# A change to a kernel

A Trainium2 kernel in raw Bass. Each change is traced through the code before it is run; then its result is given, and at the end why.

## The inputs

From the reference program:

~~~python
kernel_name = 'mk_decoder_preln_d1_seqx_r8_1adec1'
~~~

The reference program's inputs, by name, type and shape:

~~~text
x: float32 [16, 100, 128]
ctx_1024: float32 [16, 1444, 128]
mask_BxSxS2_bk1: bool [16, 100, 1444]
L0_attn_WQ: float32 [128, 128]
L0_attn_WK: float32 [128, 128]
L0_attn_WV: float32 [128, 128]
L0_xattn_W_Q: float32 [1024, 128]
L0_xattn_b_Q: float32 [1024]
L0_xattn_W_K: float32 [1024, 128]
L0_xattn_b_K: float32 [1024]
L0_xattn_W_V: float32 [1024, 128]
L0_xattn_b_V: float32 [1024]
L0_xattn_W_out: float32 [128, 1024]
L0_xattn_b_out: float32 [128]
L0_ffn_Wg: float32 [128, 16]
L0_ffn_W1: float32 [16, 128, 256]
L0_ffn_b1: float32 [16, 256]
L0_ffn_W11: float32 [16, 128, 256]
L0_ffn_b11: float32 [16, 256]
L0_ffn_W2: float32 [16, 256, 128]
L0_ffn_b2: float32 [16, 128]
L0_ffn_Ws1: float32 [128, 512]
L0_ffn_bs1: float32 [512]
L0_ffn_Ws11: float32 [128, 512]
L0_ffn_bs11: float32 [512]
L0_ffn_Ws2: float32 [512, 128]
L0_ffn_bs2: float32 [128]
~~~

## The kernel

This version passes the check below. Parts that the changes do not touch are left out, as marked.

~~~python
from contextlib import ExitStack
import concourse.bass as bass
from concourse import mybir
F32 = mybir.dt.float32
F32R = mybir.dt.float32r
U8 = mybir.dt.uint8
U32, I32 = mybir.dt.uint32, mybir.dt.int32
ALU = mybir.AluOpType
ACT = mybir.ActivationFunctionType
AX = mybir.AxisListType
NB, S, D = 16, 100, 128
SK = 1444
H, DK = 16, 64
NE, HID = 16, 256
# ... lines 15 to 21 left out
CB = 4
# ... lines 23 to 26 left out
STACK = 3 * LASTK
CW = 362
SKP = 4 * CW
PW = SKP + STACK
FT = 12
# ... lines 32 to 37 stand in the diff
STEPS = [(g, k) for g in range(NG) for k in range(0, KT, KPB[g])]
NSTEP = len(STEPS)
PSLOTS = 6
TSLOTS = 4
MSLOTS = 3
QROUNDS = H // 2
PREP = 3 + QROUNDS
def tiles_of(g):
    return [2 * g, 2 * g + 1] + ([FT] if g == NG - 1 else [])
def rows_of(t):
    return 128 if t < FT else HALF
# ... lines 49 to 52 left out
def period():
# ... lines 54 to 56 left out
    total, at, out = sum(cost), 0.0, []
    for c, (kind, db, j) in zip(cost, steps):
        out.append(((at + c / 2) / total, kind, db, j))
        at += c
    for n in range(2 * NT):
        out.append(((n + 0.5) / (2 * NT), "score", 0, n))
    out.append((0.41, "project", -1, 0))
    for r, at in enumerate((0.453, 0.493, 0.534, 0.588, 0.621, 0.701, 0.728, 0.774, 0.861, 0.888, 0.941)):
        out.append((at, "prep", 1, r))
# ... lines 66 to 76 left out
def shared_banks():
    rounds, groups = {}, {}
    last, current = ("prep", 0, PREP - 1), None
    for turn in range(2):
        for _, kind, db, j in ORDER:
# ... lines 82 to 90 left out
        last, current = (last[0], last[1] - 1, last[2]), (current[0], current[1] - 1)
    return rounds, groups
ROUNDS, GROUPS = shared_banks()
def later(items):
    out = []
    for at, kind, db, j in items:
        out.append((at - LENGTH, kind, db - 1, j) if at >= LENGTH else (at, kind, db, j))
# ... lines 98 to 100 left out
    for n, kind, db, j in ORDER:
# ... lines 102 to 112 left out
    for n, kind, db, j in ORDER:
# ... lines 114 to 126 left out
def pool_order():
    out = []
    for n, kind, db, j in ORDER:
        if kind == "score" and j % 2 == 0:
            t = j // 2 + 1
            out.append((n + 0.5, "bias", db if t < NT else db + 1, t % NT))
        if kind == "score" and j % 2:
            out.append((n + 4.6, "norm", db, j // 2))
        elif kind == "prep" and j >= 3:
            out.append((n + 1.6, "prep", db, j))
# ... lines 137 to 147 stand in the diff
            Wg, W1, b1, W11, b11, W2, b2, Ws1, bs1, Ws11, bs11, Ws2, bs2, out):
    with ExitStack() as whole:
        def psum_banks(n, name):
            return whole.enter_context(nc.psum_tensor(name, [128, n, 512], F32))
        def keep(name, shape, dt=F32):
            return whole.enter_context(nc.sbuf_tensor(name, shape, dt))
        banks = psum_banks(8, "banks")
# ... lines 155 to 162 left out
        with ExitStack() as attentions:
            def held(name, shape, dt=F32):
                return attentions.enter_context(nc.sbuf_tensor(name, shape, dt))
            A_hi, A_lo = held("A_hi", [128, H, D], F32R), held("A_lo", [128, H, D], F32R)
            VO = held("VO", [128, H, 2, D], F32R)
            u = held("u", [128, H])
            c_all = held("c_all", [128, NB, NT])
            nat = held("nat", [128, KT, D])
            nat_in = attentions.enter_context(nc.semaphore("nat_in"))
            self_attention(nc, x, wq_s, wk_s, wv_s, W_Q, b_Q, W_K, b_K, W_V, b_V, W_out, b_out,
                           banks, ident, A_hi, A_lo, VO, u, c_all,
                           x1_dram, n2hi_dram, n2lo_dram, ctx_in, nat, nat_in, xs_dram, xs_zeroed)
            cross_attention(nc, ctx_in, mask, banks, ident, A_hi, A_lo, VO, u, c_all,
                            x1_dram, n2hi_dram, n2lo_dram, x2_dram, nat, nat_in)
        experts(nc, Wg, W1, b1, W11, b11, W2, b2, Ws1, bs1, Ws11, bs11, Ws2, bs2,
                banks, ident, x2_dram, xs_dram, yk_dram, xs_zeroed, out)
class Chain:
    def __init__(self, engine, sem):
        self.engine, self.sem, self.count = engine, sem, 0
    def __call__(self, ins):
        ins.then_inc(self.sem, 1)
        self.count += 1
        self.engine.wait_ge(self.sem, self.count)
def load_ctx(sp, nat, ctx_b, nat_in):
    sp.dma_start(nat[:, 0:KT - 1, :], ctx_b[0:(KT - 1) * 128, :].rearrange("(t p) d -> p t d", p=128))\
        .then_inc(nat_in, 16)
    for n in range(3):
        sp.dma_start(nat[n * LASTK:(n + 1) * LASTK, KT - 1, :], ctx_b[(KT - 1) * 128:SK, :]).then_inc(nat_in, 16)
def self_attention(nc, x, wq_s, wk_s, wv_s, W_Q, b_Q, W_K, b_K, W_V, b_V, W_out, b_out,
                   banks, ident, A_hi, A_lo, VO, u, c_all,
                   x1_dram, n2hi_dram, n2lo_dram, ctx_in, nat, nat_in, xs_dram, xs_zeroed):
    with ExitStack() as ctx:
        def sb(name, shape, dt=F32):
            return ctx.enter_context(nc.sbuf_tensor(name, shape, dt))
        def sem(name):
            return ctx.enter_context(nc.semaphore(name))
# ... lines 199 to 210 left out
        wQ, wK, wV = sb("wQ", [DK, H, D]), sb("wK", [DK, H, D]), sb("wV", [DK, H, D])
        wo = sb("wo", [D, H * DK])
        woT = sb("woT", [DK, H, D])
        bQ, bK, bV = sb("bQ", [DK, H]), sb("bK", [DK, H]), sb("bV", [DK, H])
        bo = sb("bo", [1, D])
        bVrep = sb("bVrep", [DK, H, S])
        bb = sb("bb", [DK, H])
        bbrep = sb("bbrep", [DK, QR, H])
        ones = sb("ones", [DK, S])
        wpad = sb("wpad", [128, 2 * 128 - H])
# ... lines 221 to 243 left out
        def cols(c):
            return slice(c * CB * S, (c + 1) * CB * S)
        def chunk(t, c):
            return t[:, c * CB:(c + 1) * CB, :]
        def bank(n, rows=128, width=512, a=None):
            p = banks[0:rows, n, 0:width]
            return p if a is None else p.rearrange("p (a n) -> p a n", a=a)
# ... lines 251 to 253 left out
        with nc.Block() as block:
            @block.sync
            def _(sp):
# ... lines 257 to 262 left out
                load_ctx(sp, nat, ctx_in[0], nat_in)
# ... lines 264 to 276 left out
            def _(pool):
# ... lines 278 to 291 left out
                pool.tensor_copy(bbrep[:, :, :], bb[:, :].unsqueeze(1).to_broadcast([DK, QR, H]))\
                    .then_inc(bias_made, 1)
                pool.wait_ge(wv_in, 16 * 4)
                pool.tensor_copy(bVrep[:, :, :], bV[:, :].unsqueeze(2).to_broadcast([DK, H, S]))\
# ... lines 296 to 302 left out
            def _(act):
# ... lines 304 to 317 left out
                for c in range(NC):
                    act.wait_ge(xT_ready, c + 1)
                    act.copy(xnT[:, cols(c)], bank(c, width=CB * S)).then_inc(xT_copied, 1)
# ... lines 321 to 328 left out
                for c in range(NC):
                    act.wait_ge(q_ready, c + 1)
                    act.copy(qT[:, cols(c)], bank(c, width=CB * S)).then_inc(q_copied, 1)
                for c in range(NC):
                    act.wait_ge(v_ready, c + 1)
                    act.copy(chunk(v, c), bank(c, S, a=CB)).then_inc(v_copied, 1)
# ... lines 335 to 337 left out
                for c in range(NC):
                    act.wait_ge(pT_ready, c + 1)
                    act.copy(chunk(prT, c), bank(c, S, CB * S, a=CB)).then_inc(pT_copied, 1)
                for c in range(NC):
                    std(NC + c)
                for c in range(NC):
                    act.wait_ge(nT_ready, c + 1)
                    act.copy(n2hi[:, cols(c)], bank(c, width=CB * S)).then_inc(nT_hi, 1)
            @block.vector
            def _(dve):
                link = Chain(dve, dve_chain)
                def norm(c, n):
                    cs = slice(c * CB, (c + 1) * CB)
# ... lines 351 to 359 left out
                def scale(c, n):
                    cs = slice(c * CB, (c + 1) * CB)
# ... lines 362 to 376 left out
                dve.tensor_copy(kcol[:, :], bank(wbank(R_SMALL))[:, 2 * H:2 * H + 1]).then_inc(w_done, 1)
# ... lines 378 to 380 left out
                for n in range(4):
                    dve.wait_ge(w_hi, n + 1)
                    dve.scalar_tensor_tensor(A_lo[:, 4 * n:4 * n + 4, :], bank(wbank(R_A + n), a=4), 0.125,
                                             A_hi[:, 4 * n:4 * n + 4, :].bitcast(F32), ALU.mult, ALU.subtract)\
                        .then_inc(w_done, 1)
                for n in range(4):
                    dve.wait_ge(w_hi, 4 + n + 1)
                    dve.tensor_tensor(VO[:, 4 * n:4 * n + 4, 1, :], bank(wbank(R_VO + n), a=4),
                                      VO[:, 4 * n:4 * n + 4, 0, :].bitcast(F32), ALU.subtract).then_inc(w_done, 1)
# ... lines 390 to 394 left out
                for c in range(NC):
                    cs = slice(c * CB, (c + 1) * CB)
# ... lines 397 to 399 left out
                    link(dve.tensor_reduce(rmax[:, cs], chunk(pr, c), AX.X, ALU.max))
                    dve.tensor_tensor(chunk(pr, c), chunk(pr, c),
                                      rmax[:, cs].unsqueeze(2).to_broadcast([S, CB, S]), ALU.subtract)\
                        .then_inc(s_shifted, 1)
                for c in range(NC):
                    cs = slice(c * CB, (c + 1) * CB)
                    dve.wait_ge(s_exp, c + 1)
                    link(dve.tensor_reduce(rsum[:, cs], chunk(pr, c), AX.X, ALU.add))
                    link(dve.reciprocal(rinv[:, cs], rsum[:, cs]))
                for c in range(NC):
                    dve.wait_ge(o_ready, c + 1)
                    for n in range(CB):
                        b = c * CB + n
                        last = dve.scalar_tensor_tensor(xt[:, b, :], bank(4 + c, S, a=CB)[:, n, :], rinv[:, b:b + 1],
                                                        xt[:, b, :], ALU.mult, ALU.add)
# ... lines 415 to 419 left out
                for c in range(NC):
                    dve.tensor_tensor(chunk(xt, c), chunk(xt, c),
                                      const_row[:, :].unsqueeze(1).to_broadcast([S, CB, D]), ALU.add)\
                        .then_inc(x1_ready, 1)
                for c in range(NC):
                    dve.wait_ge(nT_hi, c + 1)
                    dve.tensor_tensor(n2lo[:, cols(c)], bank(c, width=CB * S), n2hi[:, cols(c)].bitcast(F32),
                                      ALU.subtract).then_inc(nT_lo, 1)
                dve.wait_ge(w_ready, R_C + 1)
                dve.tensor_scalar(c_all[:, :, 0:FT], bank(4, width=NB * FT, a=NB), kcol[:, 0:1], 0.125,
                                  ALU.add, ALU.mult)
                link(dve.tensor_scalar(c_all[:, :, FT:NT], bank(5, width=NB, a=NB), kcol[:, 0:1], 0.125,
                                       ALU.add, ALU.mult))
            @block.tensor
            def _(pe):
# ... lines 435 to 442 left out
                for h in range(H):
                    pe.matmul(small[:, h:h + 1], wK[:, h, :], bQ[:, h:h + 1], start=True, stop=True)
                    pe.matmul(small[:, H + h:H + h + 1], wQ[:, h, :], bK[:, h:h + 1], start=True, stop=True)
                pe.matmul(small[:, 2 * H:2 * H + 1], bbrep[:, :, :].rearrange("j q h -> j (q h)"), ones[:, 0:1],
# ... lines 447 to 477 left out
                for h in range(H):
# ... lines 479 to 526 left out
                def c_rows(dst, first, n, step, offsets):
                    for part, xs in enumerate((n2hi, n2lo)):
                        xv = xs[:, :].bitcast(F32).rearrange("p (b q) -> p b q", b=NB)
                        for j in offsets:
                            xj = xv[:, :, first + j:first + j + step * (n - 1) + 1:step]
                            last = pe.matmul(dst, wpad[:, 128 - H - H * j:256 - H - H * j], xj,
                                             start=(part == 0 and j == 0), stop=(part == 1 and j == offsets[-1]))
                    return last
                c_rows(bank(4, width=NB * FT, a=NB), 0, FT, QR, range(QR))
                c_rows(bank(5, width=NB, a=NB), FT * QR, 1, 1, range(S - FT * QR)).then_inc(w_ready, 1)
def cross_attention(nc, ctx_in, mask, banks, ident, A_hi, A_lo, VO, u, c_all,
                    x1_dram, n2hi_dram, n2lo_dram, x2_dram, nat, nat_in):
    with ExitStack() as ctx:
        def sb(name, shape, dt=F32):
            return ctx.enter_context(nc.sbuf_tensor(name, shape, dt))
        def sem(name):
            return ctx.enter_context(nc.semaphore(name))
        def pair(name, shape, dt=F32):
# ... lines 545 to 551 stand in the diff
        masks = [sb(f"mask{i}", [128, SK], U8) for i in range(MSLOTS)]
        mask_half = sb("mask_half", [HALF, SK], U8)
        bias = pair("bias", [128, SKP])
        probs = [sb(f"probs{i}", [128, PW]) for i in range(PSLOTS)]
# ... lines 556 to 558 left out
        oT_hi, oT_lo = sb("oT_hi", [128, S * H], F32R), sb("oT_lo", [128, S * H], F32R)
        c_cur = pair("c_cur", [128, NT])
        nmax = sb("nmax", [128, 2, PSLOTS + 1])
        rsum = sb("row_sum", [128, PSLOTS + 1])
# ... lines 563 to 569 stand in the diff
        mask_half_in = sem("mask_half_in")
        c_here = sem("c_here")
        ctx_split = sem("ctx_split")
        ctx_hi_made = sem("ctx_hi_made")
        bias_ready = sem("bias_ready")
        scores_ready, scores_taken = sem("scores_ready"), sem("scores_taken")
        exp_done, recip_done, probs_ready = sem("exp_done"), sem("recip_done"), sem("probs_ready")
        turned, turned_hi, turned_lo = sem("turned"), sem("turned_hi"), sem("turned_lo")
        values_done = sem("values_done")
# ... lines 579 to 584 stand in the diff
        S_BANK, T_BANK, O_BANK = 0, 4, 6
        def out_bank(g):
            return O_BANK + g % 2
# ... lines 588 to 593 stand in the diff
            return (NSTEP * b_odd + j) % TSLOTS
        def slot(t):
            return t % PSLOTS if t < FT else PSLOTS
        def prob(t):
            return probs[t % PSLOTS] if t < FT else probs_half
        def known(b):
            return isinstance(b, int)
        def here(b, db):
            return not known(b) or 0 <= b + db < NB
        def wait(engine, sem, b, per, plus):
            if not known(b) or b * per + plus > 0:
                engine.wait_ge(sem, at(b, per, plus))
        def periods(engine, emit):
            for b in range(-1, NB + 1):
                emit(b, b % 2)
# ... lines 609 to 624 stand in the diff
                    x_b = x1_dram[b] if known(b) else x1_dram[bass.ds(b, 1)].rearrange("a k d -> (a k) d")
                    sp.dma_start(x1[odd][:, :], x_b).then_inc(x1_in[odd], 16)
                def load_mask(b, t):
                    q0, nq = t * QR, rows_of(t) // H
                    if known(b):
                        src = mask[b, q0:q0 + nq, :]
                    else:
                        src = mask[bass.ds(b, 1), q0:q0 + nq, :].rearrange("a q k -> (a q) k")
# ... lines 633 to 641 stand in the diff
                    if here(b, 1):
                        load_rows(b + 1, 1 - odd)
                    if known(b) and b < 0:
                        load_x1(0, 0)
                    for t in range(NT):
# ... lines 647 to 658 stand in the diff
            @block.gpsimd
            def _(pool):
# ... lines 661 to 668 stand in the diff
                for n, (fill, first) in enumerate(((-1.0, LASTK), (0.0, 2 * LASTK), (0.0, LASTK))):
                    pool.affine_select(out=signs[:, n:n + 1], in_=signs[:, n:n + 1], compare_op=ALU.is_ge, fill=fill,
                                       base=-first, pattern=[[0, 1]], channel_multiplier=1).then_inc(signed, 1)
                pool.wait_ge(signed, 6)
# ... lines 673 to 676 left out
                def emit(b, odd):
                    def make_bias(db, t):
                        i = odd if db == 0 else 1 - odd
                        n = rows_of(t)
                        if t == 0:
                            b_abs = b + db
                            wait(pool, bias_ready, b_abs, NT, -NT)
                            src = c_all[:, b_abs, :] if known(b_abs) else \
                                c_all[:, bass.ds(b_abs, 1), :].rearrange("p a t -> p (a t)")
                            pool.tensor_copy(c_cur[i][:, :], src).then_inc(c_here, 1)
                            wait(pool, c_here, b_abs, 1, 1)
                        if t < FT:
# ... lines 689 to 695 stand in the diff
                    for _, kind, db, j in order:
                        if not here(b, db):
                            continue
# ... lines 699 to 705 stand in the diff
                            pool.tensor_scalar(prob(j)[0:n, SKP:PW].rearrange("p (a k) -> p a k", a=3),
                                               prob(j)[0:n, FIRST:SK].unsqueeze(1).to_broadcast([n, 3, LASTK]),
                                               rinv[0:n, s:s + 1], 1.0, ALU.mult, ALU.mult).then_inc(probs_ready, 1)
                        elif kind == "split":
                            i = 1 - odd
# ... lines 711 to 717 stand in the diff
                                .then_inc(ctx_hi_made, 1)
                            wait(pool, ctx_hi_made, b + db, 5, j + 1)
                            pool.tensor_tensor(ctx_lo[i][:, part, :], nat[:, part, :],
                                               ctx_hi[i][:, part, :].bitcast(F32), ALU.subtract)\
                                .then_inc(ctx_split, 1)
                            if j == 2:
# ... lines 724 to 727 left out
                                wait(pool, ctx_hi_made, b + db, 5, 5)
                                pool.tensor_tensor(ctx_lo[i][:, KT - 1, :], rest[:, :],
                                                   ctx_hi[i][:, KT - 1, :].bitcast(F32), ALU.add)\
                                    .then_inc(ctx_split, 1)
# ... lines 732 to 743 stand in the diff
            def _(act):
                order = act_order()
                def emit(b, odd):
                    for _, kind, db, j in order:
# ... lines 748 to 750 left out
                        if kind == "exp":
                            n, s = rows_of(j), slot(j)
                            wait(act, scores_taken, b + db, 2 * NT, 2 * j + 2)
                            act.activation(prob(j)[0:n, 0:SKP], prob(j)[0:n, 0:SKP], ACT.Exp,
                                           bias=nmax[0:n, 1, s:s + 1], scale=-1.0,
                                           accum_out=rsum[0:n, s:s + 1]).then_inc(exp_done, 1)
                        elif kind == "step":
# ... lines 758 to 761 left out
                            act.copy(pT_hi[tslot(i, j)][:, 0:w], banks[:, T_BANK + j % 2, 0:w]).then_inc(turned_hi, 1)
                        elif kind == "out":
                            wait(act, values_done, b + db, NSTEP, steps_to(j))
                            wait(act, proj_ready, b + db, 1, 0)
                            act.copy(by_head(oT_hi, j), banks[:, out_bank(j), 0:WIDTH[j]]
                                     .rearrange("p (q h) -> p h q", h=H)).then_inc(out_hi, 1)
                        elif kind == "prep":
                            if j < 3:
                                wait(act, prep_ready, b + db, PREP, j + 1)
                                w = min(512, SKP - 512 * j)
                                src = banks[:, misc_bank(kind, j), 0:512]
                                if j == 2:
                                    act.copy(ctxT_hi[i][:, 1024:1408], src[:, 0:384])
                                    act.copy(ctxT_hi[i][:, 1408:SKP], src[:, 384:384 + SKP - 1408]).then_inc(prep_hi, 1)
                                else:
                                    act.copy(ctxT_hi[i][:, 512 * j:512 * j + w], src[:, 0:w]).then_inc(prep_hi, 1)
# ... lines 778 to 785 stand in the diff
                order = dve_order()
                def emit(b, odd):
                    for _, kind, db, j in order:
                        if not here(b, db):
                            continue
                        i = odd if db == 0 else 1 - odd
                        if kind == "score":
                            t, half = j // 2, j % 2
                            n, s = rows_of(t), slot(t)
                            if half == 0:
                                wait(dve, bias_ready, b + db, NT, t + 1)
                                if t >= FT:
                                    wait(dve, turned, b + db, NSTEP, 0)
                                elif t >= PSLOTS:
                                    wait(dve, turned, b + db, NSTEP, steps_to(group_of(t - PSLOTS)))
                                else:
# ... lines 802 to 811 stand in the diff
                                ALU.add, ALU.min, nmax[0:n, half, s:s + 1]).then_inc(scores_taken, 1)
                        elif kind == "recip":
                            n, s = rows_of(j), slot(j)
                            wait(dve, exp_done, b + db, NT, j + 1)
                            dve.reciprocal(rinv[0:n, s:s + 1], rsum[0:n, s:s + 1]).then_inc(recip_done, 1)
                        elif kind == "step":
# ... lines 818 to 820 left out
                            p_hi, p_lo, turn = (t[:, 0:w] for t in (pT_hi[tslot(i, j)], pT_lo[tslot(i, j)],
                                                                    banks[:, T_BANK + j % 2, :]))
                            if STEPS[j][1] + KPB[g] < KT:
                                dve.tensor_tensor(p_lo, turn, p_hi.bitcast(F32), ALU.subtract).then_inc(turned_lo, 1)
                            else:
                                full = w - WIDTH[g]
                                if full:
                                    dve.tensor_tensor(p_lo[:, 0:full], turn[:, 0:full], p_hi[:, 0:full].bitcast(F32),
                                                      ALU.subtract)
                                dve.scalar_tensor_tensor(p_lo[0:STACK, full:w], turn[0:STACK, full:w],
                                                         signs[0:STACK, 2:3], p_hi[0:STACK, full:w].bitcast(F32),
                                                         ALU.mult, ALU.subtract).then_inc(turned_lo, 1)
                        elif kind == "out":
                            wait(dve, out_hi, b + db, NG, j + 1)
                            dve.tensor_tensor(by_head(oT_lo, j), banks[:, out_bank(j), 0:WIDTH[j]]
                                              .rearrange("p (q h) -> p h q", h=H), by_head(oT_hi, j).bitcast(F32),
                                              ALU.subtract).then_inc(out_lo, 1)
                        elif kind == "prep":
                            src = banks[:, misc_bank(kind, j), 0:512]
                            if j < 3:
                                wait(dve, prep_hi, b + db, PREP, j + 1)
                                w = min(512, SKP - 512 * j)
                                if j == 2:
                                    dve.tensor_tensor(ctxT_lo[i][:, 1024:1408], src[:, 0:384],
                                                      ctxT_hi[i][:, 1024:1408].bitcast(F32), ALU.subtract)
                                    dve.tensor_tensor(ctxT_lo[i][:, 1408:SKP], src[:, 384:384 + SKP - 1408],
                                                      ctxT_hi[i][:, 1408:SKP].bitcast(F32), ALU.subtract)\
                                        .then_inc(prep_read, 1)
                                else:
                                    dve.tensor_tensor(ctxT_lo[i][:, 512 * j:512 * j + w], src[:, 0:w],
                                                      ctxT_hi[i][:, 512 * j:512 * j + w].bitcast(F32), ALU.subtract)\
                                        .then_inc(prep_read, 1)
                            else:
                                wait(dve, prep_ready, b + db, PREP, j + 1)
                                n = j - 3
                                wait(dve, q_split, b + db, QROUNDS, n - 1)
                                parts = src[:, 0:4 * S].rearrange("p (h a q) -> p a h q", h=2, a=2)
                                dve.tensor_tensor(qf[n % 2][:, :, :], parts[:, 0, :, :],
                                                  u[:, 2 * n:2 * n + 2].unsqueeze(2).to_broadcast([128, 2, S]),
                                                  ALU.add).then_inc(qf_begun, 1)
                                wait(dve, qf_begun, b + db, QROUNDS, n + 1)
                                dve.tensor_tensor(qf[n % 2][:, :, :], parts[:, 1, :, :], qf[n % 2][:, :, :],
                                                  ALU.add).then_inc(prep_read, 1)
                        elif kind == "project":
                            wait(dve, proj_ready, b + db, 1, 1)
                            wait(dve, x1_in[i], b + db, 8, 8 if i else 16)
                            out_main, out_rest = (banks[0:S, misc_bank(kind, 0), n * D:(n + 1) * D] for n in range(2))
                            dve.tensor_tensor(x2[i][:, :], out_main, x1[i][:, :], ALU.add).then_inc(x2_begun, 1)
                            wait(dve, x2_begun, b + db, 1, 1)
                            dve.tensor_tensor(x2[i][:, :], out_rest, x2[i][:, :], ALU.add).then_inc(x2_ready, 1)
# ... lines 871 to 877 stand in the diff
                    if n == 0:
# ... lines 879 to 884 stand in the diff
                            for c in (2 * half, 2 * half + 1):
                                last = pe.matmul(banks[:, S_BANK + c, 0:CW], qpart[:, rows],
                                                 kpart[:, c * CW:(c + 1) * CW], start=first, stop=qpart is ql[i])
                    last.then_inc(scores_ready, 1)
                def turn(b, j):
                    g, k0 = STEPS[j]
                    if k0 == 0:
                        wait(pe, probs_ready, b, NT, tiles_of(g)[-1] + 1)
                    wait(pe, turned_lo, b, NSTEP, j - 1)
                    for kk in range(KPB[g]):
                        k = k0 + kk
                        c0, m = (k * 128, 128) if k < KT - 1 else (SKP, STACK)
                        for n, t in enumerate(tiles_of(g)):
                            at_col = kk * WIDTH[g] + n * 128
                            last = pe.transpose(banks[0:m, T_BANK + j % 2, at_col:at_col + 128],
                                                prob(t)[:, c0:c0 + m], ident[:, :])
                    last.then_inc(turned, 1)
                def values(b, i, j):
# ... lines 903 to 905 left out
                    if k0 == 0:
                        wait(pe, out_lo, b, NG, g - 1)
                        kind, db, r = GROUPS[g]
                        if kind == "project":
                            wait(pe, x2_ready, b + db, 1, 1)
                        elif known(b):
                            pe.wait_ge(prep_read, min(PREP * (b + db) + r + 1, PREP * NB))
                        else:
                            wait(pe, prep_read, b + db, PREP, r + 1)
                        if g == 0:
                            wait(pe, ctx_split, b, 4, 4)
                    for kk in range(KPB[g]):
                        k = k0 + kk
                        cs = slice(kk * w, (kk + 1) * w)
                        if k == KT - 1:
                            last = pe.matmul(banks[:, out_bank(g), 0:w], ctx_lo[i][0:STACK, k, :],
                                             pT_lo[tslot(i, j)][0:STACK, cs], start=False, stop=True)
                            continue
                        for stationary, moving in ((ctx_hi[i], pT_hi), (ctx_hi[i], pT_lo), (ctx_lo[i], pT_hi)):
                            last = pe.matmul(banks[:, out_bank(g), 0:w], stationary[:, k, :], moving[tslot(i, j)][:, cs],
                                             start=(k == 0 and stationary is ctx_hi[i] and moving is pT_hi),
                                             stop=False)
                    last.then_inc(values_done, 1)
                def prep(b, i, r):
                    wait(pe, prep_read, b, PREP, r)
                    wait(pe, x2_ready, b, 1, -1)
# ... lines 932 to 934 left out
                    if r < 3:
                        if r == 0:
                            wait(pe, nat_in, b, 64, 64)
                        for n in range(4):
                            last = pe.transpose(banks[:, bank, n * 128:(n + 1) * 128], nat[:, 4 * r + n, :], ident[:, :])
                    else:
                        if r == 3:
                            wait(pe, rows_in[i], b, 16, 16 if i else 32)
                        for k in range(2):
                            h = 2 * (r - 3) + k
                            dst = banks[:, bank, 2 * k * S:2 * (k + 1) * S]
                            pe.matmul(dst, A_hi[:, h, :], n2[i][:, :, :].rearrange("p a q -> p (a q)"),
                                      start=True, stop=False)
                            last = pe.matmul(dst[:, 0:S], A_lo[:, h, :], n2[i][:, 0, :], start=False, stop=True)
                    last.then_inc(prep_ready, 1)
                def project(b):
                    wait(pe, out_lo, b, NG, NG)
                    if known(b):
                        pe.wait_ge(prep_read, min(PREP * (b + 2), PREP * NB))
                    else:
                        wait(pe, prep_read, b, PREP, 2 * PREP)
                    both, main = (banks[0:S, misc_bank("project", 0), 0:w] for w in (2 * D, D))
                    for h in range(H):
                        last_head = h == H - 1
# ... lines 959 to 982 left out
TT = (NTOK + 127) // 128
TPAD = TT * 128
TG = [slice(4 * g, min(4 * g + 4, TT)) for g in range((TT + 3) // 4)]
NTG = len(TG)
LASTROWS = NTOK - (TT - 1) * 128
CT = 400
# ... lines 989 to 1004 left out
def experts(nc, Wg, W1, b1, W11, b11, W2, b2, Ws1, bs1, Ws11, bs11, Ws2, bs2,
            banks, ident, x2_dram, xs_dram, yk_dram, xs_zeroed, out):
    with ExitStack() as ctx:
        def sb(name, shape, dt=F32):
            return ctx.enter_context(nc.sbuf_tensor(name, shape, dt))
        def sem(name):
            return ctx.enter_context(nc.semaphore(name))
        def pair(name, shape, dt=F32):
            return [sb(f"{name}{i}", shape, dt) for i in range(2)]
# ... lines 1014 to 1017 left out
        rows = pair("rows", [128, TT, RW])
# ... lines 1019 to 1032 left out
        before, ones = sb("before", [128, 128]), sb("ones128", [128, 128])
# ... lines 1034 to 1093 left out
        def wait(engine, sem, value):
            if value > 0:
                engine.wait_ge(sem, value)
# ... lines 1097 to 1106 left out
        with nc.Block() as block:
            @block.sync
            def _(sp):
# ... lines 1110 to 1120 left out
                for n in range(2):
                    cs = slice(n * HID, (n + 1) * HID)
# ... lines 1123 to 1151 left out
            def _(pool):
# ... lines 1153 to 1159 left out
                pool.memset(before[:, :], 0.0).then_inc(before_begun, 1)
# ... lines 1161 to 1201 left out
            def _(act):
# ... lines 1203 to 1214 left out
                def split_hi(i, e):
                    act.wait_ge(w_in[i % RAWS], 48 * (i // RAWS + 1))
                    act.copy(up_hi[:, e, :], up_raw[i % RAWS][:, :]).then_inc(hi_done, 1)
                    act.copy(down[:, e, :, 0, :], down_raw[i % RAWS][:, :, :]).then_inc(hi_done, 1)
                std(0)
                for g in range(NTG):
# ... lines 1221 to 1223 left out
                    act.copy(t_hi[:, tcols(g)], bank(g, width=128 * ntiles(g))).then_inc(tT_hi, 1)
# ... lines 1225 to 1227 left out
                act.copy(bs_cols[:, :, :], bank(7, width=2 * HT, a=2)).then_inc(b_copied, 1)
                act.wait_ge(e_bias_in, 16 * 6)
                act.copy(b_both[:, :], b_raw[:, :]).then_inc(b_hi_done, 1)
# ... lines 1231 to 1233 left out
                for n in range(NU + 1):
                    if n:
                        act.wait_ge(hid_done, n)
                        wait(act, sh_down, n - SLOTS)
                        act.copy(h_hi[(n - 1) % SLOTS], hid[(n - 1) % SLOTS][:, :]).then_inc(hhi_done, 1)
# ... lines 1239 to 1243 left out
                    act.activation(act_out[n % 2][:, :], bank(2 * (n % 2), width=CT), ACT.Silu,
                                   bias=bs_cols[:, 0, j:j + 1]).then_inc(silu_done, 1)
                    split_hi(2 + n, n)
                def x_split(g):
                    act.wait_ge(x_turned, g + 1)
                    wait(act, up_ready, 4 * (g - 1))
                    act.copy(x_hi[g % 2], bank(g % 2)).then_inc(x_hi_done, 1)
                act.wait_ge(sh_down, NU)
                x_split(0)
                for i in range(NSLOT + 2):
# ... lines 1254 to 1259 left out
                    if 1 <= i <= NSLOT:
# ... lines 1261 to 1263 left out
                        act.copy(hT_hi[k % 2], bank(4 + k % 2, width=HID)).then_inc(ht_hi, 1)
# ... lines 1265 to 1272 left out
            def _(dve):
                link = Chain(dve, e_chain)
                dve.memset(y[LASTROWS:128, TT - 1, :], 0.0)
                def norm(g):
# ... lines 1277 to 1286 left out
                    dve.tensor_scalar(st3[:, 2, ts], st3[:, 0, ts], 1.0 / D, EPS, ALU.mult, ALU.add).then_inc(e_var, 1)
# ... lines 1288 to 1294 left out
                def split_lo(i, e):
                    dve.wait_ge(hi_done, 2 * i + 1)
                    dve.tensor_tensor(up_lo[:, e, :], up_raw[i % RAWS][:, :], up_hi[:, e, :].bitcast(F32),
                                      ALU.subtract).then_inc(split_done, 1)
                    dve.wait_ge(hi_done, 2 * i + 2)
                    dve.tensor_tensor(down[:, e, :, 1, :], down_raw[i % RAWS][:, :, :],
                                      down[:, e, :, 0, :].bitcast(F32), ALU.subtract).then_inc(split_done, 1)
# ... lines 1302 to 1308 left out
                dve.tensor_tensor(wg_lo[:, :], wg[:, :], wg_hi[:, :].bitcast(F32), ALU.subtract).then_inc(wg_split, 1)
                for g in range(NTG):
                    dve.wait_ge(tT_hi, g + 1)
                    dve.tensor_tensor(t_lo[:, tcols(g)], bank(g, width=128 * ntiles(g)), t_hi[:, tcols(g)].bitcast(F32),
                                      ALU.subtract).then_inc(tT_lo, 1)
# ... lines 1314 to 1339 left out
                dve.tensor_tensor(top[:, 2, :], top[:, 1, :], top[:, 0, :], ALU.subtract).then_inc(g_diff, 1)
# ... lines 1341 to 1372 left out
                dve.tensor_scalar(owner_i[:, :], owner[0:1, :], 1.0, None, ALU.subtract).then_inc(owners_set, 1)
# ... lines 1374 to 1379 left out
                def out_copy(c):
                    dve.wait_ge(sh_down, HT * (c + 1))
                    dve.tensor_scalar(yT[:, c * CT:(c + 1) * CT], bank(6 + c % 2, width=CT), bs2_col[:, 0:1], None,
                                      ALU.add).then_inc(out_copied, 1)
                dve.wait_ge(b_copied, 1)
                for n in range(NU + 1):
# ... lines 1386 to 1392 left out
                    if n:
# ... lines 1394 to 1396 left out
                        dve.tensor_tensor(h_lo[k], hid[k][:, :], h_hi[k].bitcast(F32), ALU.subtract).then_inc(hlo_done, 1)
# ... lines 1398 to 1408 left out
                for i in range(NSLOT + 2):
# ... lines 1410 to 1416 left out
                    if 1 <= i <= NSLOT:
                        k = i - 1
                        dve.wait_ge(ht_hi, k + 1)
                        dve.tensor_tensor(hT_lo[k % 2], bank(4 + k % 2, width=HID), hT_hi[k % 2].bitcast(F32),
                                          ALU.subtract).then_inc(ht_lo, 1)
                    if i >= 2:
# ... lines 1423 to 1425 left out
                        dve.scalar_tensor_tensor(ys[k % YSLOTS], bank(6 + k % 2, width=D), gate_col[:, k:k + 1],
                                                 y_part[k % 2], ALU.mult, ALU.add).then_inc(ys_done, 1)
# ... lines 1428 to 1431 left out
                for g in range(NTG):
# ... lines 1433 to 1436 left out
                    dve.tensor_tensor(y[p, ts, :], y[p, ts, :], yk[p, ts, D:2 * D], ALU.add).then_inc(y_added, 1)
            @block.tensor
            def _(pe):
# ... lines 1440 to 1449 left out
                for g in range(NTG):
                    pe.wait_ge(tT_lo, g + 1)
                    for t in range(TG[g].start, TG[g].stop):
                        dst = bank(4)[:, t * NE:(t + 1) * NE]
                        cs = slice(t * 128, (t + 1) * 128)
# ... lines 1455 to 1458 left out
                def places():
                    pe.wait_ge(e_consts, NCONST)
                    pe.wait_ge(chosen_done, 3)
                    dst, wide = bank(5, width=TT * NE), "p t e -> p (t e)"
# ... lines 1463 to 1466 left out
                def unit(n):
                    c, j = UNITS[n]
                    half, m = divmod(j, 2)
# ... lines 1470 to 1472 left out
                    for k in range(2):
                        dst = bank(2 * (n % 2) + k, width=CT)
# ... lines 1475 to 1479 left out
                def down_unit(n):
                    c, j = UNITS[n]
                    half, m = divmod(j, 2)
# ... lines 1483 to 1486 left out
                    dst = bank(6 + c % 2, width=CT)
# ... lines 1488 to 1507 left out
                def up(i, e):
                    g, cs = i // 4, slice(i % 4 * 128, i % 4 * 128 + 128)
# ... lines 1510 to 1512 left out
                    dst = bank(2 + i % 2)
# ... lines 1514 to 1518 left out
                    pe.matmul(dst, x_lo[g % 2][:, cs], w_hi, start=False, stop=True).then_inc(up_ready, 1)
# ... lines 1520 to 1526 left out
                def lower(i, e):
                    pe.wait_ge(ht_lo, i + 1)
                    wait(pe, ys_done, i - 1)
                    dst = bank(6 + i % 2)
# ... lines 1531 to 1580 left out
~~~

## The check

Each version is built for the chip and then run in the instruction-level simulator with its race detector on. The run must end, and the outputs must be finite and agree with the reference within bounds. A version can fail by a data race, a semaphore race, a deadlock, NaN or inf, wrong values, a read of memory that it has not written, or a refusal by the build. The simulator fills memory that was never written with NaN and refuses most reads of bytes that still belong to an earlier tile. The race detector takes semaphore waits and drains, with what follows from them, as order. Queue order serves between TensorE's matmuls and transposes, except in the row-tile case below; on another engine it does not order a compute instruction's write after an earlier compute instruction's read, whatever the distance. It also counts as data races, when nothing orders them, two engines on one PSUM bank and 32-partition quadrant, reads included; two matmuls from different row tiles of one tiling mode into one bank and quadrant; and two Pool instructions in which different Q7 cores both read or both write the same 16 partitions, the cores being counted from each operand's start partition. A wait on an engine's compute instruction covers its earlier compute instructions. Most reads of SBUF or PSUM bytes last written under another tensor's name are refused, padding included.

## Change 1, to the kernel above

~~~diff
--- before.py
+++ after.py
@@ -32,6 +32,8 @@
 NT = FT + 1
 QR = 128 // H
 HALF = 64
+REST = FT * QR
+Q_HI, Q_LO = REST * H + HALF, REST * H + 2 * HALF
 NG = 6
 WIDTH = [256] * 5 + [320]
 KPB = [2] * 5 + [1]
@@ -137,11 +139,6 @@
     for n in range(3):
         out.append(((0.42 + 0.08 * n) * LENGTH, "split", 1, n))
     return later(out)
-def wait_apart(engine, sem, b, per, plus, passed):
-    if not isinstance(b, int) or b * per + plus > 0:
-        engine.wait_ge(sem, at(b, per, plus))
-        if not isinstance(b, int):
-            engine.sem_inc(passed, 1)
 def at(b, per, plus):
     return b * per + plus
 def decoder(nc, x, ctx_in, mask, wq_s, wk_s, wv_s, W_Q, b_Q, W_K, b_K, W_V, b_V, W_out, b_out,
@@ -545,7 +542,7 @@
             return [sb(f"{name}{i}", shape, dt) for i in range(2)]
         ctx_hi, ctx_lo = pair("ctx_hi", [128, KT, D], F32R), pair("ctx_lo", [128, KT, D], F32R)
         ctxT_hi, ctxT_lo = pair("ctxT_hi", [128, SKP], F32R), pair("ctxT_lo", [128, SKP], F32R)
-        qh, ql = pair("qh", [128, NT * 128], F32R), pair("ql", [128, NT * 128], F32R)
+        qh, ql = pair("qh", [128, Q_LO + HALF], F32R), pair("ql", [128, REST * H], F32R)
         qf = pair("qf", [128, 2, S])
         n2 = pair("n2", [128, 2, S], F32R)
         x1, x2 = pair("x1", [S, D]), pair("x2", [S, D])
@@ -563,7 +560,6 @@
         rinv = sb("row_inv", [128, PSLOTS + 1])
         signs, rest = sb("signs", [128, 3]), sb("rest", [128, D])
         zeroed, signed = sem("zeroed"), sem("signed")
-        passed_sp, passed_pool, passed_dve = sem("passed_sp"), sem("passed_pool"), sem("passed_dve")
         rows_in = [sem("rows_in0"), sem("rows_in1")]
         x1_in = [sem("x1_in0"), sem("x1_in1")]
         mask_in = [sem(f"mask_in{i}") for i in range(MSLOTS)]
@@ -579,6 +575,7 @@
         out_hi, out_lo = sem("out_hi"), sem("out_lo")
         prep_ready, prep_hi, prep_read = sem("prep_ready"), sem("prep_hi"), sem("prep_read")
         q_split = sem("q_split")
+        low_added = sem("low_added")
         qf_begun = sem("qf_begun")
         x2_begun = sem("x2_begun")
         proj_ready, x2_ready, x2_stored = sem("proj_ready"), sem("x2_ready"), sem("x2_stored")
@@ -588,6 +585,9 @@
         def by_head(t, g):
             q0 = 256 * g // H
             return t[:, :].rearrange("p (h q) -> p h q", h=H)[:, :, q0:q0 + WIDTH[g] // H]
+        def by_head_q(t, at, n):
+            nq = REST if at == 0 else S - REST
+            return t[:, at:at + nq * H].rearrange("p (q h) -> p h q", h=H)[:, 2 * n:2 * n + 2, :]
         def misc_bank(kind, r):
             return O_BANK + 1 - ROUNDS[kind, r][0] % 2
         def tslot(b_odd, j):
@@ -609,16 +609,16 @@
         with nc.Block() as block:
             @block.sync
             def _(sp):
-                sp.wait_ge(zeroed, 2 * 3 + 1)
+                sp.wait_ge(zeroed, 2 * 2 + 1)
                 def load_rows(b, odd):
                     for part, w in enumerate((n2hi_dram, n2lo_dram)):
-                        wait_apart(sp, prep_ready, b, PREP, -PREP, passed_sp)
+                        wait(sp, prep_ready, b, PREP, -PREP)
                         w_b = w[b] if known(b) else w[bass.ds(b, 1)].rearrange("a k d -> (a k) d")
                         sp.dma_start(n2[odd][:, part, :].bitcast(F32), w_b).then_inc(rows_in[odd], 16)
                     if known(b) and b == 0:
                         return
-                    wait_apart(sp, ctx_split, b, 4, 0, passed_sp)
-                    wait_apart(sp, prep_ready, b, PREP, 3 - PREP, passed_sp)
+                    wait(sp, ctx_split, b, 4, 0)
+                    wait(sp, prep_ready, b, PREP, 3 - PREP)
                     load_ctx(sp, nat, ctx_in[b] if known(b) else ctx_in[bass.ds(b, 1)].rearrange("a k d -> (a k) d"),
                              nat_in)
                 def load_x1(b, odd):
@@ -633,9 +633,9 @@
                     dst = masks[t % MSLOTS] if t < FT else mask_half
                     if t < FT:
                         before = t - MSLOTS + 1 if t >= MSLOTS else t - MSLOTS - 1 + 1
-                        wait_apart(sp, bias_ready, b, NT, before, passed_sp)
+                        wait(sp, bias_ready, b, NT, before)
                     else:
-                        wait_apart(sp, bias_ready, b, NT, 0, passed_sp)
+                        wait(sp, bias_ready, b, NT, 0)
                     sp.dma_start(dst[:, :], src.unsqueeze(1).to_broadcast([nq, H, SK]))\
                         .then_inc(mask_in[t % MSLOTS] if t < FT else mask_half_in, 16)
                 def emit(b, odd):
@@ -647,12 +647,12 @@
                         if here(b, 0):
                             load_mask(b, t)
                         if t == 9 and here(b, -1):
-                            wait_apart(sp, x2_ready, b, 1, 0, passed_sp)
+                            wait(sp, x2_ready, b, 1, 0)
                             dst = x2_dram[bass.ds((b - 1) * S, S), :] if not known(b) else \
                                 x2_dram[(b - 1) * S:b * S, :]
                             sp.dma_start(dst, x2[1 - odd][:, :]).then_inc(x2_stored, 16)
                     if here(b, 0) and here(b, 1):
-                        wait_apart(sp, x2_stored, b, 16, 0, passed_sp)
+                        wait(sp, x2_stored, b, 16, 0)
                         load_x1(b + 1, 1 - odd)
                 periods(sp, emit)
                 sp.wait_ge(x2_stored, 16 * NB)
@@ -661,8 +661,7 @@
                 pool.memset(probs_half[:, :], 0.0).then_inc(zeroed, 1)
                 for i in range(2):
                     pool.memset(bias[i][:, SK:SKP], PAD).then_inc(zeroed, 1)
-                    for t in (qh, ql):
-                        pool.memset(t[i][:, S * H:NT * 128].bitcast(F32), 0.0).then_inc(zeroed, 1)
+                    pool.memset(qh[i][:, REST * H:Q_HI].bitcast(F32), 0.0).then_inc(zeroed, 1)
                 for n, value in enumerate((1.0, -1.0, 1.0)):
                     pool.memset(signs[:, n:n + 1], value).then_inc(signed, 1)
                 pool.wait_ge(signed, 3)
@@ -689,7 +688,7 @@
                             wait(pool, mask_in[t % MSLOTS], b + db, 16 * (FT // MSLOTS), 16 * (t // MSLOTS + 1))
                         else:
                             wait(pool, mask_half_in, b + db, 16, 16)
-                        wait_apart(pool, scores_taken, b + db, 2 * NT, 2 * (t - 1), passed_pool)
+                        wait(pool, scores_taken, b + db, 2 * NT, 2 * (t - 1))
                         src = masks[t % MSLOTS] if t < FT else mask_half
                         pool.tensor_scalar(bias[(t + i) % 2][0:n, 0:SK], src[:, :], MASKED, c_cur[i][0:n, t:t + 1],
                                            ALU.mult, ALU.add).then_inc(bias_ready, 1)
@@ -699,7 +698,7 @@
                         if kind == "bias":
                             make_bias(db, j)
                         elif kind == "norm":
-                            wait_apart(pool, recip_done, b + db, NT, j + 1, passed_pool)
+                            wait(pool, recip_done, b + db, NT, j + 1)
                             n, s = rows_of(j), slot(j)
                             pool.tensor_scalar(prob(j)[0:n, 0:FIRST], prob(j)[0:n, 0:FIRST], rinv[0:n, s:s + 1], 1.0,
                                                ALU.mult, ALU.mult)
@@ -711,7 +710,7 @@
                             part = slice(4 * j, 4 * j + 4)
                             if j == 0:
                                 wait(pool, values_done, b + db, NSTEP, -NSTEP)
-                                wait_apart(pool, nat_in, b + db, 64, 64, passed_pool)
+                                wait(pool, nat_in, b + db, 64, 64)
                             if j == 2:
                                 part = slice(8, KT - 1)
                             pool.tensor_scalar(ctx_hi[i][:, part, :], nat[:, part, :], 1.0, 1.0, ALU.mult, ALU.mult)\
@@ -732,12 +731,13 @@
                         elif kind == "prep":
                             i, n = 1 - odd, j - 3
                             wait(pool, prep_hi, b + db, PREP, j + 1)
-                            dst = ql[i][:, 0:S * H].rearrange("p (q h) -> p h q", h=H)[:, 2 * n:2 * n + 2, :]
-                            hi = qh[i][:, 0:S * H].rearrange("p (q h) -> p h q", h=H)[:, 2 * n:2 * n + 2, :]
-                            pool.tensor_tensor(dst, qf[n % 2][:, :, :], hi.bitcast(F32), ALU.subtract)\
-                                .then_inc(q_split, 1)
+                            for dst, qs in ((by_head_q(qh[i], Q_LO, n), slice(REST, S)),
+                                            (by_head_q(ql[i], 0, n), slice(0, REST))):
+                                hi = by_head_q(qh[i], Q_HI if qs.start else 0, n)
+                                last = pool.tensor_tensor(dst, qf[n % 2][:, :, qs], hi.bitcast(F32), ALU.subtract)
+                            last.then_inc(q_split, 1)
                 def start():
-                    pool.wait_ge(zeroed, 2 * 3 + 1)
+                    pool.wait_ge(zeroed, 2 * 2 + 1)
                 start()
                 periods(pool, emit)
             @block.scalar
@@ -778,8 +778,8 @@
                             else:
                                 wait(act, prep_read, b + db, PREP, j + 1)
                                 n = j - 3
-                                dst = qh[i][:, 0:S * H].rearrange("p (q h) -> p h q", h=H)[:, 2 * n:2 * n + 2, :]
-                                act.copy(dst, qf[n % 2][:, :, :]).then_inc(prep_hi, 1)
+                                act.copy(by_head_q(qh[i], Q_HI, n), qf[n % 2][:, :, REST:S])
+                                act.copy(by_head_q(qh[i], 0, n), qf[n % 2][:, :, 0:REST]).then_inc(prep_hi, 1)
                 periods(act, emit)
             @block.vector
             def _(dve):
@@ -802,10 +802,15 @@
                                     wait(dve, turned, b + db, NSTEP, steps_to(group_of(t + PSLOTS)) - NSTEP)
                             else:
                                 wait(dve, scores_taken, b + db, 2 * NT, j)
-                            wait_apart(dve, scores_ready, b + db, 2 * NT, j + 1, passed_dve)
+                            wait(dve, scores_ready, b + db, 2 * NT, j + 1)
                             cs = slice(half * 2 * CW, (half + 1) * 2 * CW)
                             src = banks[0:n, S_BANK + 2 * half:S_BANK + 2 * half + 2, 0:CW]
                             first = -PAD if half == 0 else nmax[0:n, 0, s:s + 1]
+                            if t == FT:
+                                low = bias[(t + i) % 2][0:n, cs].rearrange("p (a k) -> p a k", a=2)
+                                dve.tensor_tensor(low, banks[n:2 * n, S_BANK + 2 * half:S_BANK + 2 * half + 2, 0:CW], low,
+                                                  ALU.add).then_inc(low_added, 1)
+                                wait(dve, low_added, b + db, 2, half + 1)
                             dve.tensor_tensor_reduce(
                                 prob(t)[0:n, cs].rearrange("p (a k) -> p a k", a=2), src,
                                 bias[(t + i) % 2][0:n, cs].rearrange("p (a k) -> p a k", a=2), -1.0, first,
@@ -871,7 +876,7 @@
                 periods(dve, emit)
             @block.tensor
             def _(pe):
-                pe.wait_ge(zeroed, 2 * 3 + 1)
+                pe.wait_ge(zeroed, 2 * 2 + 1)
                 def score(b, i, n):
                     t, half = n // 2, n % 2
                     rows = slice(t * 128, (t + 1) * 128)
@@ -879,6 +884,14 @@
                         wait(pe, q_split, b, QROUNDS, QROUNDS)
                         wait(pe, prep_read, b, PREP, PREP)
                     wait(pe, scores_taken, b, 2 * NT, n - 1)
+                    if t == FT:
+                        for at_col, kpart in ((Q_HI, ctxT_hi[i]), (REST * H, ctxT_lo[i])):
+                            for c in (2 * half, 2 * half + 1):
+                                last = pe.matmul(banks[:, S_BANK + c, 0:CW], qh[i][:, at_col:at_col + 2 * HALF],
+                                                 kpart[:, c * CW:(c + 1) * CW], start=kpart is ctxT_hi[i],
+                                                 stop=kpart is ctxT_lo[i])
+                        last.then_inc(scores_ready, 1)
+                        return
                     for qpart, kparts in ((qh[i], (ctxT_hi[i], ctxT_lo[i])), (ql[i], (ctxT_hi[i],))):
                         for kpart in kparts:
                             first = qpart is qh[i] and kpart is ctxT_hi[i]
~~~

### Trace

1. The diff, in its order.
- Constants: `REST = 96`, `Q_HI = 1536 + 64 = 1600`, `Q_LO = 1664`.
- `wait_apart` is removed. Its calls become `wait`, and the `passed_*` semaphores go.
- `qh` grows to 1728 columns and `ql` shrinks to 1536.
- `low_added` and `by_head_q` are new.
- The `zeroed` waits change from 7 to 5, and the memsets now cover only `qh[:, 1536:1600]`.
- Pool prep makes two subtracts, and ACT prep makes two copies.
- DVE gets an extra add for `t == FT`, in place on `bias`.
- PE gets its own branch for `t == FT`.

2. `wait_apart` against `wait`. For an integer `b` the old function waited when `b * per + plus > 0` and made no `sem_inc`. `periods` runs `for b in range(-1, NB + 1)`, so `b` is always an integer. `wait` has the same condition and threshold. No `passed_*` increment existed at run time, so none is lost. Whether a left-out line still names `wait_apart` cannot be seen; all printed uses are replaced.

3. `zeroed`. The increments are one for `probs_half`, then per `i` one for `bias` and one for `qh`: 1 + 2·2 = 5. The SP, Pool and PE waits each ask for 2·2+1 = 5, so all five are covered and none can hang.

4. Who fills `qh`? ACT writes `by_head_q(qh[i], 0, n)`, where `at == 0` gives `nq = 96`, so columns 0:1536. It also writes `by_head_q(qh[i], Q_HI, n)` with `nq = 4`, so 1600:1664. Pool writes `Q_LO`, columns 1664:1728, which ends exactly at the width `Q_LO + HALF`. The memset covers 1536:1600. For n = 0, 3 and 7 the head slices are 0:2, 6:8 and 14:16, so all 16 heads are filled after eight rounds. Shapes: [128, 2, 4] against `qf[..., 96:100]`, and [128, 2, 96] against `0:96`. They match. `hi` for the `Q_LO` destination uses `Q_HI`, since `qs.start` is 96; for `ql` it uses 0. Right pairing.

5. `ql` has 1536 columns. Who reads further? The ordinary score branch handles t ≤ 11, with rows up to 12·128 = 1536. The last tile returns before that branch. In bounds.

6. Ordering of the two-part writes. ACT increments `prep_hi` on the second copy only, and Pool increments `q_split` on the second subtract only. A wait on an engine's compute instruction covers its earlier compute instructions. Pool waits `prep_hi` ≥ PREP·b+j+1 before both subtracts, and PE at n == 0 waits for all QROUNDS of `q_split`. Both Pool operands start at partition 0, so no different cores share partitions.

7. Can ACT or Pool overwrite `qh[i]` while PE still reads it for two batches earlier? Prep of batch b+1 goes PE `prep_ready`, then DVE, then `prep_read`, then ACT, then `prep_hi`, then Pool. PE issues that prep after the scores of b-1, and the Trainium skill's tensor page says matmuls complete in program order. So `prep_ready` covers the old reads. `qf[n % 2]` is rewritten only after `q_split` ≥ n-1, which is round n-2's last subtract, covering its first subtract, and through `prep_hi` both ACT copies.

8. PE arithmetic for t = 12. First stationary `qh[:, 1600:1728]` = [hi | lo] with `ctxT_hi` and start: rows 0:64 get hi·chi, rows 64:128 get lo·chi. Second stationary `qh[:, 1536:1664]` = [0 | hi] with `ctxT_lo`: rows 0:64 add 0, rows 64:128 add hi·clo. The sum of both halves is the old three-term product. Start is given once per bank (banks 0,1 or 2,3), over all four quadrants with M = 128, and the second matmul in each bank accumulates. No open group is cleared.

9. Score counts. The branch makes one `scores_ready` increment per half, n = 24 and 25, as before; `return` skips the common increment. PE waits `scores_taken` ≥ 26b + n-1, so the previous user n-2 of the banks was drained. The new DVE read of rows 64:128 stands before `scores_taken`'s instruction and is completed by the `low_added` wait.

10. The new DVE operand: `banks[64:128, two banks, 0:362]` in PSUM with `low` in SBUF at partition 0, output at partition 0. Only one tensor comes from PSUM, which the PSUM page permits. Only one is in SBUF, so the two-SBUF-quadrant hang does not apply. 64 partitions from 64 stay inside 128. Shapes are [64, 2, 362] on all three. The output is exactly in place, element for element. Legal.

11. `low_added`: batch 0 waits 1 and 2; batch 7 waits 15 and 16; batch 15 waits 31 and 32. There are two increments per batch on DVE, each awaited before the next, so the read-after-write into `tensor_tensor_reduce` is ordered and no other increment can meet the wait.

12. Does the in-place write race with Pool's bias? Tile 12 uses buffer i. DVE waited `bias_ready` ≥ 13b+13 at half 0. The next writer of buffer i is tile 1 of the next batch, (1 + 1-i) % 2 = i, waiting `scores_taken` ≥ 26(b+1)+0, so all 26 are taken. Tile 0 uses the other buffer, waiting for 24, which covers tile 11. Clean.

13. Columns 1444:1448 are harder: `cs` at half 1 is 724:1448, while Pool rewrites only `0:SK`. So DVE adds into the PAD bytes written once by memset. Is this write ordered after tile 10's half-1 read? Before it DVE executes `wait(dve, scores_taken, ..., j)` with j = 25, which covers n = 21. Ordered. Tiles of later batches read it after the `low_added` wait.

14. Does PAD drift matter? What is added is lo·chi + hi·clo for the context columns 1444:1448. `ctxT` there comes from the transposed tile 11, whose rows 36:40 hold a duplicate of the context loaded by `load_ctx`, so it is finite and never unwritten. The term is a rounding residue, added eight times per buffer. PAD's definition is left out; a value meant to mask a column dwarfs such residues, so exp of those columns stays zero.

15. Masked entries: `MASKED + c + low` merely changes the order of an addition. The minimum and the exponent read the same completed sum, so maximum and probabilities agree. Rows 64:128 of `probs_half` stay zero.

16. Space: `qh` gains 2·64·4 = 512 bytes and `ql` loses 2·128·4 = 1024. It falls. Semaphores fall by two.

17. Weighing. No fault is met in the printed lines. The riskiest new access is the in-place add into `bias`, including its PAD columns. It is closed by `wait(dve, scores_taken, b + db, 2 * NT, j)` before it and `wait(dve, low_added, b + db, 2, half + 1)` after it. The residual doubt is PAD's unseen size and the builder's view of the partition-64 PSUM operand. The forecast is that it passes.

Verdict before the run: it passes the check (chance of passing: 88 in 100).

### Result

The version passed the check.

## Why change 1 passed

A near version failed with a data race:

~~~text
RaceCondition: Single-core race (core 0)
WRITE(qf0) without proper synchronization with prior op READ(qf0) which is Pool instruction #40, but this WRITE is only synchronized with Pool instructions through #39.
Prior Instruction I-1415 :  PL TensorTensor out=[dt.float32r@qh0_set+1600:[[1664, 128], [1, 2], [16, 4]]] in=[dt.float32@qf0_set+96:[[200, 128], [100, 2], [1, 4]], dt.float32@qh0_set+1536:[[1664, 128], [1, 2], [16, 4]]] op=AluOpType.subtract  update:S[beside_made]++1
[cut]
~~~

From that version to this one (the hunks that bear on the fault; 7 others are left out):

~~~diff
--- before.py
+++ after.py
@@ -575,5 +576,5 @@
         prep_ready, prep_hi, prep_read = sem("prep_ready"), sem("prep_hi"), sem("prep_read")
         q_split = sem("q_split")
-        beside_made, low_added = sem("beside_made"), sem("low_added")
+        low_added = sem("low_added")
         qf_begun = sem("qf_begun")
         x2_begun = sem("x2_begun")
@@ -727,13 +732,11 @@
                             i, n = 1 - odd, j - 3
                             wait(pool, prep_hi, b + db, PREP, j + 1)
-                            dst = ql[i][:, 0:S * H].rearrange("p (q h) -> p h q", h=H)[:, 2 * n:2 * n + 2, :]
-                            hi = qh[i][:, 0:S * H].rearrange("p (q h) -> p h q", h=H)[:, 2 * n:2 * n + 2, :]
-                            pool.tensor_tensor(dst, qf[n % 2][:, :, :], hi.bitcast(F32), ALU.subtract)\
-                                .then_inc(q_split, 1)
-                            beside = qh[i][:, S * H:NT * 128].rearrange("p (q h) -> p h q", h=H)[:, 2 * n:2 * n + 2, :]
-                            pool.tensor_tensor(beside, qf[n % 2][:, :, REST:S], hi[:, :, REST:S].bitcast(F32),
-                                               ALU.subtract).then_inc(beside_made, 1)
+                            for dst, qs in ((by_head_q(qh[i], Q_LO, n), slice(REST, S)),
+                                            (by_head_q(ql[i], 0, n), slice(0, REST))):
+                                hi = by_head_q(qh[i], Q_HI if qs.start else 0, n)
+                                last = pool.tensor_tensor(dst, qf[n % 2][:, :, qs], hi.bitcast(F32), ALU.subtract)
+                            last.then_inc(q_split, 1)
                 def start():
-                    pool.wait_ge(zeroed, 2 + 1)
+                    pool.wait_ge(zeroed, 2 * 2 + 1)
                 start()
                 periods(pool, emit)
@@ -883,9 +886,9 @@
                     wait(pe, scores_taken, b, 2 * NT, n - 1)
                     if t == FT:
-                        wait(pe, beside_made, b, QROUNDS, QROUNDS)
-                        for kpart, m in ((ctxT_hi[i], 128), (ctxT_lo[i], HALF)):
+                        for at_col, kpart in ((Q_HI, ctxT_hi[i]), (REST * H, ctxT_lo[i])):
                             for c in (2 * half, 2 * half + 1):
-                                last = pe.matmul(banks[0:m, S_BANK + c, 0:CW], qh[i][:, t * 128:t * 128 + m],
-                                                 kpart[:, c * CW:(c + 1) * CW], start=m == 128, stop=m == HALF)
+                                last = pe.matmul(banks[:, S_BANK + c, 0:CW], qh[i][:, at_col:at_col + 2 * HALF],
+                                                 kpart[:, c * CW:(c + 1) * CW], start=kpart is ctxT_hi[i],
+                                                 stop=kpart is ctxT_lo[i])
                         last.then_inc(scores_ready, 1)
                         return
~~~

The place most likely to break was the reuse of `qf[n % 2]`. Each prep round now has two Pool subtracts reading it: one for `slice(REST, S)` and one for `slice(0, REST)`. DVE rewrites that buffer two rounds later, behind `wait(dve, q_split, b + db, QROUNDS, n - 1)`. Round n therefore waits for rounds 0 to n-2 of its batch.

The passing code puts the increment on the second subtract, `last.then_inc(q_split, 1)`. By the check's rule, a wait on an engine's compute instruction covers its earlier compute instructions, so one count covers both reads.

The near version raised `q_split` on the first subtract and issued the `beside` subtract afterwards, with only `beside_made`. The only printed wait on `beside_made` is PE's; DVE has none. The message fits: the read is Pool instruction #40, reading `qf0_set+96` and updating `beside_made`, while the write is ordered only through #39. That is likely the subtract that carried `q_split`. The writer is not named; it is likely DVE's first add into `qf[n % 2]`. The deciding rule comes from the check text and the message. A chip run of either version is not run.

The trace in hindsight. The forecast was right. Step 7 decided it: it closed the reuse of `qf` with `q_split` on the last subtract, "covering its first subtract", and step 6 had set out that increment. Step 17 ranked the in-place add into `bias` as riskiest, while the near version failed on `qf`. Step 7's order of prep after the scores of b-1 rests on a left-out order. Step 14 rests on PAD's left-out value. The pass settles, for the simulator, both doubts of step 17: PAD's size and the PSUM operand at partition 64.

To carry over. When one read of a reused buffer is split into two instructions, check that the semaphore the buffer's next writer waits on covers the last of those reads, as it does when that read or a later compute instruction of its engine raises it; a separate semaphore on the later read does not by itself help a writer that waits on it neither directly nor through another engine.
